# A change to a kernel

A Trainium2 kernel in Tile for eight cores. Each change is traced through the code before it is run; then its result is given, and at the end why.

## The inputs

From the reference program:

~~~python
kernel_name = 'mk_xattn_ffn_d1_seqx_r8_0a059a'
~~~

The reference program's inputs, by name, type and shape, before any split over the cores:

~~~text
x: bfloat16 [4, 256, 256]
ctx_1024: bfloat16 [4, 256, 128]
L0_xattn_in_proj_w: bfloat16 [256, 128]
L0_xattn_conv_w: bfloat16 [256, 4]
L0_xattn_conv_b: bfloat16 [256]
L0_xattn_x_proj_w: bfloat16 [40, 256]
L0_xattn_dt_proj_w: bfloat16 [256, 8]
L0_xattn_dt_proj_b: bfloat16 [256]
L0_xattn_A_log: bfloat16 [256, 16]
L0_xattn_D: bfloat16 [256]
L0_ffn_Wg: bfloat16 [256, 8]
L0_ffn_w1: bfloat16 [8, 256, 1024]
L0_ffn_w2: bfloat16 [8, 1024, 256]
~~~

## The kernel

This version passes the check below.

~~~python
from concourse import mybir
import concourse.bass as bass
ALU = mybir.AluOpType
ACT = mybir.ActivationFunctionType
ENG = mybir.EngineType
BF = mybir.dt.bfloat16
F32 = mybir.dt.float32
RG = [list(range(8))]
AX = mybir.AxisListType.X
def input_shard_spec():
    batch = ("core_b", "hbm")
    return {
        "x": (batch, None, None),
        "ctx_1024": (batch, None, None),
        "L0_xattn_dt_proj_w": ("core_a", None),
        "L0_xattn_dt_proj_b": ("core_a",),
        "L0_xattn_A_log": ("core_a", None),
        "L0_xattn_D": ("core_a",),
        "L0_ffn_w1": (("core_a", "core_b", "hbm"), None, None),
        "L0_ffn_w2": (("core_a", "core_b", "hbm"), None, None),
    }
NCH = 2
CAP = 320.0
EPS = 1e-5
CHUNKS = [(0, 64), (64, 64), (128, 64), (192, 64)]
WIDTHS = [128, 64, 32, 32]
GROUPS = [(s, t) for s in range(4) for t in (0, 8)]
def kernel(tc, ins, outs):
    nc = tc.nc
    with tc.sbuf_pool(name="sb", bufs=1) as sb, tc.sbuf_pool(name="wk", bufs=2) as wk, tc.psum_pool(name="ps", bufs=1) as ps, tc.tile_pool(name="dram", bufs=1, space=bass.MemoryType.DRAM) as dram:
        ev = [sb.tile([128, 2, 8, 64], BF, name="ev0"), sb.tile([128, 8, 2, 64], BF, name="ev1")]
        rl = [sb.tile([128, 8, n], F32, name=f"rl{c}") for c, n in enumerate((20, 10))]
        red = [sb.tile([128, 8, n], BF, name=f"red{i}") for i, n in enumerate(WIDTHS)]
        fin = [sb.tile([128, 8, n], BF, name=f"fin{i}") for i, n in enumerate(WIDTHS)]
        with tc.collective(replica_groups=RG, shared_outs=[t[:] for t in ev + rl + red + fin], sems=14) as cc:
            with tc.manual_schedule(engines={ENG.PE, ENG.DVE, ENG.Activation, ENG.Pool, ENG.SP}):
                body(tc, nc, ins, outs[0], sb, wk, ps, dram, cc, ev, rl, red, fin)
def body(tc, nc, ins, out, sb, wk, ps, dram, cc, ev, rl, red, fin):
    x, ctx = ins["x"], ins["ctx_1024"]
    V, S, T, P = nc.vector, nc.scalar, nc.tensor, nc.gpsimd
    ident = sb.tile([128, 128], BF, name="ident")
    ones = sb.tile([128, 256], BF, name="ones")
    V.memset(ones[:], 1.0)
    P.affine_select(out=ident[:], in_=ones[:, 0:128], compare_op=ALU.is_equal, fill=0.0, base=0, pattern=[[-1, 128]], channel_multiplier=1)
    x2w = [sb.tile([128, 3, 64], BF, name=f"x2w{s}") for s in range(2)]
    sqw = [sb.tile([128, 3, 64], BF, name=f"sqw{s}") for s in range(2)]
    x2b = sb.tile([128, 2, 64], BF, name="x2b")
    sqb = sb.tile([128, 2, 64], BF, name="sqb")
    x2 = [t[:, 1, :] for t in x2w] + [x2b[:, k, :] for k in range(2)]
    sq = [t[:, 1, :] for t in sqw] + [sqb[:, k, :] for k in range(2)]
    for s in range(2):
        V.memset(sqw[s][:, 0:3:2, :], 0.0)
    ctx_sb = sb.tile([128, 2, 128], BF, name="ctx_sb")
    nc.sync.dma_start(out=ctx_sb[:], in_=ctx[0].rearrange("(t p) d -> p t d", p=128))
    ip = sb.tile([128, 2, 128], BF, name="ip")
    nc.sync.dma_start(out=ip[:], in_=ins["L0_xattn_in_proj_w"].rearrange("(t p) d -> p t d", p=128))
    cw = sb.tile([128, 2, 4], BF, name="cw")
    nc.sync.dma_start(out=cw[:], in_=ins["L0_xattn_conv_w"].rearrange("(t p) k -> p t k", p=128))
    al = sb.tile([128, 16], BF, name="al")
    nc.sync.dma_start(out=al[:], in_=ins["L0_xattn_A_log"][:, :])
    xp = sb.tile([40, 256], BF, name="xp")
    nc.sync.dma_start(out=xp[:], in_=ins["L0_xattn_x_proj_w"][:, :])
    dtw = sb.tile([128, 8], BF, name="dtw")
    nc.sync.dma_start(out=dtw[:], in_=ins["L0_xattn_dt_proj_w"][:, :])
    cb = sb.tile([128, 2], BF, name="cb")
    nc.sync.dma_start(out=cb[:], in_=ins["L0_xattn_conv_b"].rearrange("(t p) -> p t", p=128))
    dtb = sb.tile([128, 1], BF, name="dtb")
    nc.sync.dma_start(out=dtb[:], in_=ins["L0_xattn_dt_proj_b"].rearrange("(p o) -> p o", o=1))
    dv = sb.tile([128, 1], BF, name="dv")
    nc.sync.dma_start(out=dv[:], in_=ins["L0_xattn_D"].rearrange("(p o) -> p o", o=1))
    xf = sb.tile([128, 2, 256], BF, name="xf")
    nc.sync.dma_start(out=xf[:], in_=x[0].rearrange("(t p) d -> p t d", p=128))
    w1 = sb.tile([128, 2, 1024], BF, name="w1")
    for q in range(2):
        nc.sync.dma_start(out=w1[:, :, q * 512:(q + 1) * 512], in_=ins["L0_ffn_w1"][0].rearrange("(t p) f -> p t f", p=128)[:, :, q * 512:(q + 1) * 512])
    wg = sb.tile([128, 2, 8], BF, name="wg")
    nc.sync.dma_start(out=wg[:], in_=ins["L0_ffn_Wg"].rearrange("(t p) k -> p t k", p=128))
    w2 = sb.tile([128, 8, 256], BF, name="w2")
    nc.sync.dma_start(out=w2[:], in_=ins["L0_ffn_w2"][0].rearrange("(t p) d -> p t d", p=128))
    S.preload_act_table_set("natural_log_exp_and_others")
    an = sb.tile([128, 16], BF, name="an")
    S.activation(an[:], al[:], ACT.Exp)
    S.preload_act_table_set("silu_and_others")
    def keep_busy(n):
        wps = ps.tile([128, 256], F32, name="wps", tag="out", bufs=2)
        for _ in range(n):
            T.matmul(wps[:], ones[:, 0:128], ones[:], start=True, stop=True)
    pidt = nc.tensor.partition_id()
    keep_busy(4)
    pid = nc.vector.partition_id()
    cwf = sb.tile([128, 8], F32, name="cwf")
    dg = sb.tile([128, 8, 128], BF, name="dg")
    cen = sb.tile([128, 128], BF, name="cen")
    V.memset(cen[:], 1.0 / 256)
    ncen = sb.tile([128, 128], BF, name="ncen")
    V.memset(ncen[:], -1.0 / 256)
    xin = sb.tile([128, 2, 4 + 256], BF, name="xin")
    V.memset(xin[:, :, 0:4], 0.0)
    wgx = sb.tile([128, 2, 9], BF, name="wgx")
    V.memset(wgx[:], 1.0 / 256)
    epsc = sb.tile([128, 2], F32, name="epsc")
    V.memset(epsc[:, 0:1], EPS)
    V.memset(epsc[:, 1:2], -0.5)
    onesf = sb.tile([128, 8], F32, name="onesf")
    V.memset(onesf[:], 1.0)
    zb = sb.tile([128, 9, 16], BF, name="zb")
    zc = zb[:, 0:8, 15]
    P.memset(zb[:], 0.0)
    P.affine_select(out=zc, in_=ones[:, 0:8], compare_op=ALU.is_ge, fill=0.0, base=0, pattern=[[-16, 8]], channel_multiplier=1)
    P.affine_select(out=zc, in_=zc, compare_op=ALU.is_ge, fill=0.0, base=15, pattern=[[16, 8]], channel_multiplier=-1)
    zf = zb[:].rearrange("p e t -> p (e t)")
    for s in range(2):
        P.memset(x2w[s][:, 0:3:2, :], 0.0)
    same, other, ust, ustf, upper = [sb.tile([128, 128], BF, name=n) for n in ("same", "other", "ust", "ustf", "upper")]
    xo = sb.tile([128, 2], BF, name="xo")
    yo = sb.tile([128, 4], BF, name="yo")
    P.memset(yo[:], 0.0)
    P.memset(xo[:], 0.0)
    P.memset(same[:], 0.0)
    for o in range(2):
        P.memset(same[64 * o:64 * o + 64, 64 * o:64 * o + 64], 1.0)
    P.tensor_tensor(other[:], ones[:, 0:128], same[:], op=ALU.subtract)
    P.affine_select(out=ust[:], in_=same[:], compare_op=ALU.is_gt, fill=0.0, base=0, pattern=[[1, 128]], channel_multiplier=-1)
    P.affine_select(out=ustf[:], in_=ones[:, 0:128], compare_op=ALU.is_gt, fill=0.0, base=0, pattern=[[1, 128]], channel_multiplier=-1)
    P.memset(upper[:, 0:64], 0.0)
    P.memset(upper[:, 64:128], 1.0)
    dA, db, hh = [], [], []
    for s, (_, w) in enumerate(CHUNKS):
        dA.append(sb.tile([128, 16, w + 2], F32, name=f"dA{s}"))
        db.append(sb.tile([128, 16, w + 2], BF, name=f"db{s}"))
        hh.append(sb.tile([128, 16, w + 2], BF, name=f"hh{s}"))
    sel = sb.tile([128, 128, 16], BF, name="sel")
    selA = sb.tile([128, 128, 16], BF, name="selA")
    idw = ident[:].rearrange("p (e t) -> p t e", t=16).unsqueeze(3).broadcast_to([128, 16, 8, 16])
    for q in range(2):
        r = slice(8 * q, 8 * q + 8)
        P.tensor_tensor(selA[:, 64 * q:64 * q + 64].rearrange("p (t e) n -> p t e n", e=8), idw[:, r], an[:].unsqueeze(1).unsqueeze(1).broadcast_to([128, 8, 8, 16]), op=ALU.mult)
    idc = sb.tile([128, 128], BF, name="idc")
    V.tensor_tensor(idc[:], ident[:], cen[:], op=ALU.subtract)
    eA, eB = [sb.tile([128, 4], BF, name=n) for n in ("eA", "eB")]
    P.memset(eA[:], 0.0)
    P.memset(eB[:], 0.0)
    V.tensor_copy(sel[:, 0:64].rearrange("p (t e) n -> p t e n", e=8), idw[:, 0:8])
    pt = ps.tile([128, 256], BF, name="pt", tag="pre", bufs=2)
    for t in range(2):
        T.transpose(pt[:, t * 128:(t + 1) * 128], ctx_sb[:, t, :], ident[:])
    cT = sb.tile([128, 256], BF, name="cT")
    V.tensor_copy(cT[:], pt[:])
    keep_busy(1)
    pip = ps.tile([128, 256], BF, name="pip", tag="pre", bufs=2)
    for t in range(2):
        T.transpose(pip[:, t * 128:(t + 1) * 128], ip[:, t, :], ident[:])
    V.tensor_copy(cwf[:], cw[:].rearrange("p t k -> p (t k)"))
    ipT = sb.tile([128, 256], BF, name="ipT")
    V.tensor_copy(ipT[:], pip[:])
    V.tensor_scalar(dg[:, 0, :], ident[:], cwf[:, 0:1], None, op0=ALU.mult)
    keep_busy(2)
    pxi = [ps.tile([128, 256], F32, name=f"pxi{t}", tag="bc", bufs=3) for t in range(2)]
    for t in range(2):
        T.matmul(pxi[t][:], ipT[:, t * 128:(t + 1) * 128], cT[:], start=True, stop=True)
    for i in range(1, 4):
        V.tensor_scalar(dg[:, i, :], ident[:], cwf[:, i:i + 1], None, op0=ALU.mult)
    V.tensor_copy(xin[:, 0, 4:132], pxi[0][:, 0:128])
    V.tensor_copy(xin[:, 0, 132:], pxi[0][:, 128:256])
    S.copy(xin[:, 1, 4:], pxi[1][:])
    for i in range(4, 8):
        V.tensor_scalar(dg[:, i, :], ident[:], cwf[:, i:i + 1], None, op0=ALU.mult)
    px = ps.tile([128, 2, 40], BF, name="px", tag="pre", bufs=2)
    for t in range(2):
        T.transpose(px[:, t, :], xp[:, t * 128:(t + 1) * 128], ident[0:40, 0:40])
    pd = ps.tile([8, 128], BF, name="pd", tag="pre", bufs=2)
    T.transpose(pd[:], dtw[:], ident[:])
    xr = sb.tile([128, 256], BF, name="xr")
    dd = sb.tile([128, 128], BF, name="dd")
    dvf = sb.tile([128, 1], F32, name="dvf")
    dtbf = sb.tile([128, 1], F32, name="dtbf")
    pu = [ps.tile([128, 256], F32, name=f"pu{t}", tag=("out", "y")[t], bufs=2 - t) for t in range(2)]
    u = sb.tile([128, 2, 256], BF, name="u")
    wdt = sb.tile([128, 2, 128], BF, name="wdt")
    xpr = sb.tile([128, 2, 2, 8, 16], BF, name="xpr")
    pdt = ps.tile([128, 2, 128], F32, name="pdt", tag="bc", bufs=3)
    for t in range(2):
        for l0, w in ((0, 128), (128, 128)) if t == 0 else ((0, 256),):
            for k in range(4):
                T.matmul(pu[t][:, l0:l0 + w], dg[:, t * 4 + k, :], xin[:, t, l0 + k + 1:l0 + k + 1 + w], start=(k == 0), stop=(k == 3))
        S.activation(u[:, t, :], pu[t][:], ACT.Silu, bias=cb[:, t:t + 1])
    dtT = sb.tile([8, 128], BF, name="dtT")
    V.tensor_copy(dtT[:], pd[:])
    V.tensor_copy(dtbf[:], dtb[:])
    for t in range(2):
        T.matmul(pdt[:, t, :], xp[0:8, t * 128:(t + 1) * 128], dtT[:], start=True, stop=True)
    S.preload_act_table_set("natural_log_exp_and_others")
    for t in range(2):
        V.tensor_copy(xpr[:, t], px[:, t, 8:40].rearrange("p (j n) -> p j n", j=2).unsqueeze(2).broadcast_to([128, 2, 8, 16]))
    V.tensor_copy(wdt[:], pdt[:])
    keep_busy(1)
    pxt = ps.tile([128, 256], BF, name="pxt", tag="pre", bufs=2)
    for t in range(2):
        T.transpose(pxt[:, t * 128:(t + 1) * 128], xf[:, t, bass.ds((pidt // 4) * 128, 128)], ident[:])
    xT = sb.tile([128, 256], BF, name="xT")
    pdl = ps.tile([128, 256], F32, name="pdl", tag="out", bufs=2)
    for t in range(2):
        T.matmul(pdl[:], wdt[:, t, :], u[:, t, :], start=(t == 0), stop=(t == 1))
    pbc = ps.tile([128, 2, 256], F32, name="pbc", tag="y", bufs=1)
    for j in range(2):
        for t in range(2):
            T.matmul(pbc[:, j, :], xpr[:, t, j].rearrange("p a n -> p (a n)"), u[:, t, :], start=(t == 0), stop=(t == 1))
    vb = sb.tile([128, 256], F32, name="vb")
    dl = sb.tile([128, 256], BF, name="dl")
    du = sb.tile([128, 256], BF, name="du")
    uo = sb.tile([128, 256], BF, name="uo")
    bc = sb.tile([128, 2, 256], BF, name="bc")
    parts = [slice(0, 64), slice(128, 256), slice(64, 128)]
    def half(c):
        return parts[c]
    def delta_s(c):
        S.activation(vb[:, half(c)], vb[:, half(c)], ACT.Exp)
        S.activation(vb[:, half(c)], vb[:, half(c)], ACT.Ln, bias=1.0)
    def delta_l(c):
        V.scalar_tensor_tensor(dl[:, half(c)], pdl[:, half(c)], dtbf[:], vb[:, half(c)], op0=ALU.add, op1=ALU.max)
    def delta_u(c):
        V.tensor_tensor(du[:, half(c)], dl[:, half(c)], uo[:, half(c)], op=ALU.mult)
    w1c = sb.tile([128, 2, 1024], BF, name="w1c")
    center_ev = []
    def center(t, q, tag="pre", bufs=2):
        pc = ps.tile([128, 512], F32, name="pc", tag=tag, bufs=bufs)
        T.matmul(pc[:], idc[:], w1[:, t, q * 512:(q + 1) * 512], start=True, stop=False)
        T.matmul(pc[:], ncen[:], w1[:, 1 - t, q * 512:(q + 1) * 512], start=False, stop=True)
        center_ev.append((w1c[:, t, q * 512:(q + 1) * 512], pc[:]))
    zr = sb.tile([128, 1], F32, name="zr")
    nzr = sb.tile([128, 1], F32, name="nzr")
    zm = sb.tile([128, 1], F32, name="zm")
    zn = sb.tile([128, 256], F32, name="zn")
    sz = sb.tile([128, 256], F32, name="sz")
    st = sb.tile([128, 6], F32, name="st")
    mv = sb.tile([128, 2], F32, name="mv")
    P.tensor_copy(sel[:, 64:128].rearrange("p (t e) n -> p t e n", e=8), idw[:, 8:16])
    for s in range(4):
        P.memset(dA[s][:, :, 0:2], 0.0)
        P.memset(db[s][:, :, 0:2], 0.0)
    V.tensor_copy(xT[:], pxt[:])
    V.tensor_copy(xr[:].unsqueeze(1), xf[:, bass.ds(pid // 4, 1), :])
    V.tensor_scalar(vb[:], pdl[:], dtbf[:], 30.0, op0=ALU.add, op1=ALU.min)
    delta_s(0)
    delta_s(2)
    V.tensor_copy(uo[:].unsqueeze(1), u[:, bass.ds(pid // 4, 1), :])
    V.bn_stats(st[:], xr[:])
    V.bn_aggr(mv[:], st[:])
    center(0, 0)
    S.copy(*center_ev.pop())
    center(1, 0)
    delta_l(0)
    V.tensor_copy(dvf[:], dv[:])
    delta_u(0)
    delta_l(2)
    V.tensor_copy(bc[:, 0, :], pbc[:, 0, :])
    pys, hcs, pdus, yms = {}, {}, {}, {}
    def gr(g):
        s, t0 = GROUPS[g]
        l0, w = CHUNKS[s]
        return s, t0, 8, l0, w
    def bc_dA(g):
        s, t0, nt, l0, w = gr(g)
        tag, bufs = ("out", 2) if g == 5 else ("bc", 3)
        pdb = ps.tile([128, nt, w], F32, name="pdb", tag=tag, bufs=bufs)
        for t in range(t0, t0 + nt):
            T.matmul(pdb[:, t - t0, :], selA[:, t * 8:(t + 1) * 8, :].rearrange("p e n -> p (e n)"), dl[:, l0:l0 + w], start=True, stop=True)
        return pdb
    def ex_dA(g, pdb):
        s, t0, nt, l0, w = gr(g)
        S.activation(dA[s][:, t0:t0 + nt, 2:], pdb[:], ACT.Exp, scale=-1.0)
    def bc_du(g):
        s, t0, nt, l0, w = gr(g)
        tag, bufs = ("out", 2) if g == 5 else ("bc", 3)
        pdu = ps.tile([128, nt, w], F32, name="pdu", tag=tag, bufs=bufs)
        for t in range(t0, t0 + nt):
            T.matmul(pdu[:, t - t0, :], sel[:, t * 8:(t + 1) * 8, :].rearrange("p e n -> p (e n)"), du[:, l0:l0 + w], start=True, stop=True)
        pdus[g] = pdu
    def ev_du(g):
        s, t0, nt, l0, w = gr(g)
        d = wk.tile([128, nt, w], BF, name="dub", bufs=3)
        S.copy(d[:], pdus[g][:])
        pdus[g] = d
    def bm(g, eng=V):
        s, t0, nt, l0, w = gr(g)
        eng.tensor_tensor(db[s][:, t0:t0 + nt, 2:], pdus[g][:] if g < 5 else pdus[g], bc[:, 0, l0:l0 + w].unsqueeze(1).broadcast_to([128, nt, w]), op=ALU.mult)
    def spread_du():
        dud = dram.tile([2, 128, 64], BF, name="dud")
        nc.sync.dma_start(out=dud[:].rearrange("c p l -> p c l"), in_=du[:, 128:256].rearrange("p (c l) -> p c l", c=2))
        for c, t0 in ((0, 8), (1, 0)):
            n = 16 - t0
            d = sb.tile([128, n, 64], BF, name=f"dus{c}")
            nc.sync.dma_start(out=d[:], in_=dud[c].rearrange("(e t) l -> e t l", t=16)[:, t0:16].unsqueeze(1).broadcast_to([8, 16, n, 64]))
            for k in range(n // 8):
                pdus[5 + c + k] = d[:, 8 * k:8 * k + 8]
    def scan(g):
        s, t0, nt, l0, w = gr(g)
        r = slice(t0, t0 + nt)
        V.tensor_tensor_scan(hh[s][:, r, :].rearrange("p t l -> p (t l)"), dA[s][:, r, :].rearrange("p t l -> p (t l)"), db[s][:, r, :].rearrange("p t l -> p (t l)"), 0.0, ALU.mult, ALU.add)
    def carry(g):
        s, t0, nt, _, _ = gr(g)
        wp = CHUNKS[s - 1][1] + 2
        P.tensor_copy(db[s][:, t0:t0 + nt, 1:2], hh[s - 1][:, t0:t0 + nt, wp - 1:wp])
    def cm(g, eng):
        s, t0, nt, l0, w = gr(g)
        hc = wk.tile([128, nt, w], BF, name="hc", bufs=4)
        eng.tensor_tensor(hc[:], hh[s][:, t0:t0 + nt, 2:], bc[:, 1, l0:l0 + w].unsqueeze(1).broadcast_to([128, nt, w]), op=ALU.mult)
        hcs[g] = hc
    def ysum(g):
        s, t0, nt, l0, w = gr(g)
        if t0 == 0:
            pys[s] = ps.tile([128, w], F32, name="py", tag="y", bufs=1)
            T.matmul(pys[s][:], dd[:], uo[:, l0:l0 + w], start=True, stop=False)
        for t in range(t0, t0 + nt):
            T.matmul(pys[s][:], zf[:, 15 - t:143 - t], hcs[g][:, t - t0, :], start=False, stop=(t == 15))
    every = [ev[0][:, s] for s in range(2)] + [ev[1][:, :, k] for k in range(2)]
    def finish_ym(s):
        l0, w = CHUNKS[s]
        ym = wk.tile([128, w], F32, name="ym")
        V.tensor_tensor(ym[:], pys[s][:], sz[:, l0:l0 + w], op=ALU.mult)
        yms[s] = ym
    def finish_x2(s, eng):
        l0, w = CHUNKS[s]
        xs = x2[s]
        eng.tensor_tensor(xs, yms[s][:], xT[:, l0:l0 + w], op=ALU.add)
        inc = cc.remote_dma_broadcast_einops(every[s], xs, remote_sem=cc.sems[s], repeat="R p f -> S p R f")
        cc.wait_inc(cc.sems[s], inc, acquire=[every[s]])
    hs = [sb.tile([128, 8, 256], BF, name=f"hs{s}") for s in range(2)]
    hsb = sb.tile([128, 8, 4, 128], BF, name="hsb")
    def rhs(s, t):
        return every[s][:, 4 * t:4 * t + 4]
    def relu(dst, src, eng):
        if eng == "A":
            S.activation(dst, src, ACT.Relu)
        else:
            V.tensor_scalar(dst, src, 0.0, None, op0=ALU.max)
    def up(s, fp, eng="A", tag="pre", mid=None):
        ph = ps.tile([128, 2, 4, 64], F32, name="ph", tag=tag, bufs={"pre": 2, "bc": 3}[tag])
        for j in range(2):
            f = 2 * fp + j
            for t in range(2):
                T.matmul(ph[:, j], w1c[:, t, f * 128:(f + 1) * 128], rhs(s, t), start=(t == 0), stop=(t == 1))
            if mid and j == 0:
                mid()
        if s < 2:
            dst = hs[s][:, 2 * fp:2 * fp + 2, :].rearrange("p f (b l) -> p f b l", b=4)
        else:
            dst = hsb[:, 2 * fp:2 * fp + 2, :, 64 * (s - 2):64 * (s - 1)]
        if eng:
            relu(dst, ph[:], eng)
        return dst, ph[:]
    def down(s, bp, po, f0=0, f1=8):
        for f in range(f0, f1):
            T.matmul(po, hs[s][:, f, 128 * bp:128 * bp + 128], w2[:, f, :], start=(f == 0), stop=(f == 7))
    mask = [sb.tile([128, 4, 1], BF, name=f"mask{c}") for c in range(2)]
    gall = sb.tile([128, 4, 1], F32, name="gall")
    pls = [sb.tile([128, n], F32, name=f"pls{c}") for c, n in enumerate((20, 10))]
    wgh = sb.tile([128, 9], BF, name="wgh")
    def plog(c):
        pl = ps.tile([128, 20 - 10 * c], F32, name="pl", tag="y", bufs=1)
        for k in range(2 - c):
            win = bass.ds(((pidt + 1) % 2) * 64, 128)
            xk, sk = [(w[k][:].rearrange("p a l -> p (a l)")[:, win] if c == 0 else b[:].rearrange("p a l -> p (a l)")) for w, b in ((x2w, x2b), (sqw, sqb))]
            T.matmul(pl[:, 10 * k:10 * k + 9], xk, wgh[:], start=True, stop=True)
            T.matmul(pl[:, 10 * k + 9:10 * k + 10], sk, cen[:, 0:1], start=True, stop=True)
        S.copy(pls[c][:], pl[:])
    def share(c):
        inc = cc.remote_dma_broadcast_einops(rl[c][:], pls[c][:], remote_sem=cc.sems[12 + c], repeat="R p f -> S p R f")
        cc.wait_inc(cc.sems[12 + c], inc, acquire=[rl[c][:]])
    rmk = [sb.tile([128, 4, 1], F32, name=f"rmk{c}") for c in range(2)]
    kept = sb.tile([128, 4, 1], F32, name="kept")
    mk = [mask[0][:], kept[:]]
    rt, mx, var, ex = [[sb.tile([128, 4, n], F32, name=f"{m}{c}") for c in range(2)] for m, n in (("rt", 10), ("mx", 8), ("var", 1), ("ex", 8))]
    rth = sb.tile([128, 2, 2, 20], F32, name="rth")
    def own(tile):
        return tile[:, :, bass.ds(pid, 1)]
    def total_logits(c):
        if c == 0:
            V.tensor_tensor(rth[:].rearrange("p b o n -> p (b o) n"), rl[0][:, 0:4, :], rl[0][:, 4:8, :], op=ALU.add)
            V.tensor_tensor(rt[0][:].rearrange("p (b k) n -> p b (k n)", b=2), rth[:, :, 0, :], rth[:, :, 1, :], op=ALU.add)
        else:
            V.tensor_tensor(rt[1][:], rl[1][:, 0:4, :], rl[1][:, 4:8, :], op=ALU.add)
    def top2(c):
        v = var[c]
        V.tensor_tensor(v[:], rt[c][:, :, 8:9], rt[c][:, :, 8:9], op=ALU.mult)
        V.max(mx[c][:, 0, :], rt[c][:, 0, 0:8])
        V.max(mx[c][:, 1, :], rt[c][:, 1, 0:8])
        V.tensor_tensor(v[:], rt[c][:, :, 9:10], v[:], op=ALU.subtract)
        V.max(mx[c][:, 2, :], rt[c][:, 2, 0:8])
        V.max(mx[c][:, 3, :], rt[c][:, 3, 0:8])
        V.tensor_scalar(v[:], v[:], 0.0, EPS, op0=ALU.max, op1=ALU.add)
        V.tensor_tensor(mask[c][:], own(rt[c]), mx[c][:, :, 1:2], op=ALU.is_ge)
        V.tensor_tensor(ex[c][:], rt[c][:, :, 0:8], mx[c][:, :, 0:1].broadcast_to([128, 4, 8]), op=ALU.subtract)
    def rstd_ffn(c, mid=None):
        S.activation(var[c][:], var[c][:], ACT.Ln)
        if mid:
            mid()
        S.activation(var[c][:], var[c][:], ACT.Exp, scale=-0.5)
    def softmax_in(c):
        V.tensor_tensor(ex[c][:], ex[c][:], var[c][:].broadcast_to([128, 4, 8]), op=ALU.mult)
        V.tensor_tensor(rmk[c][:], var[c][:], mk[c], op=ALU.mult)
    def softmax_exp(c):
        S.activation(ex[c][:], ex[c][:], ACT.Exp)
    def softmax_out(c, dst, mid=None):
        sm = wk.tile([128, 4, 1], F32, name="sm")
        V.tensor_reduce(sm[:], ex[c][:], AX, ALU.add)
        if mid:
            mid()
        V.tensor_tensor(rmk[c][:], own(ex[c]), rmk[c][:], op=ALU.mult)
        V.reciprocal(sm[:], sm[:])
        V.tensor_tensor(dst, rmk[c][:], sm[:], op=ALU.mult)
    gf = [sb.tile([128, 4, 1], F32, name=f"gf{c}") for c in range(2)]
    cumA, cumB = [sb.tile([128, 4], F32, name=n) for n in ("cumA", "cumB")]
    def countA():
        V.tensor_tensor_scan(cumA[:], onesf[:, 0:4], mask[0][:].rearrange("p b o -> p (b o)"), 0.0, ALU.mult, ALU.add)
        V.tensor_copy(eA[:, 1:4], cumA[:, 0:3])
        ends = cumA[:, 1:4:2]
        P.tensor_copy(xo[0:64, :], ends[0:64])
        P.tensor_copy(xo[64:128, 1:2], ends[64:128, 0:1])
        P.tensor_copy(yo[0:64, :].rearrange("p (a o) -> p a o", o=2), ends[0:64].unsqueeze(2).broadcast_to([64, 2, 2]))
        P.tensor_copy(yo[64:128, 1:3], ends[64:128, 0:1].broadcast_to([64, 2]))
        P.tensor_copy(yo[64:128, 3:4], ends[64:128, 1:2])
    def countB():
        V.tensor_tensor_scan(cumB[:], onesf[:, 0:4], mask[1][:].rearrange("p b o -> p (b o)"), 0.0, ALU.mult, ALU.add)
        V.tensor_copy(eB[:, 1:4], cumB[:, 0:3])
    def capacity():
        pp = ps.tile([128, 2, 4], F32, name="pp", tag="y", bufs=1)
        mA, mB = [mask[c][:].rearrange("p b o -> p (b o)") for c in range(2)]
        pairs = lambda t: t[:, 0:4:2].unsqueeze(2).broadcast_to([128, 2, 2])
        steps = [(ust[:], mA), (same[:], eA[:]), (other[:], xo[:].unsqueeze(2).broadcast_to([128, 2, 2])), (upper[:], pairs(mB)), (ones[:, 0:128], pairs(eB))], [(ones[:, 0:128], yo[:]), (ustf[:], mB), (ones[:, 0:128], eB[:])]
        for c in range(2):
            for k, (lhs, rhs_) in enumerate(steps[c]):
                T.matmul(pp[:, c, :], lhs, rhs_, start=(k == 0), stop=(k == len(steps[c]) - 1))
        return pp
    def keep(pp, c, dst, src):
        V.scalar_tensor_tensor(dst, pp[:, c, :].unsqueeze(2), CAP, src, op0=ALU.is_lt, op1=ALU.mult)
    b0 = bc_dA(0)
    ex_dA(0, b0)
    bc_du(0)
    b1 = bc_dA(1)
    ex_dA(1, b1)
    S.copy(bc[:, 1, :], pbc[:, 1, :])
    bm(0)
    delta_u(2)
    V.tensor_scalar(dd[:], ident[:], dvf[:], None, op0=ALU.mult)
    P.tensor_tensor(zr[:], mv[:, 1:2], epsc[:, 0:1], op=ALU.add)
    P.tensor_tensor(zr[:], zr[:], epsc[:, 1:2], op=ALU.pow)
    P.tensor_scalar(nzr[:], zr[:], -1.0, None, op0=ALU.mult)
    P.tensor_tensor(zm[:], mv[:, 0:1], zr[:], op=ALU.mult)
    P.tensor_scalar(zn[:], xr[:], mv[:, 0:1], zr[:], op0=ALU.subtract, op1=ALU.mult)
    scan(0)
    bc_du(1)
    ev_du(1)
    b2 = bc_dA(2)
    bc_du(2)
    ex_dA(2, b2)
    bm(1)
    S.activation(sz[:], xr[:], ACT.Exp, scale=nzr[:], bias=zm[:])
    S.activation(sz[:], sz[:], ACT.Ln, bias=1.0)
    S.activation(sz[:], sz[:], ACT.Exp, scale=-1.0)
    b3 = bc_dA(3)
    center(0, 1)
    ev_du(2)
    delta_s(1)
    keep_busy(3)
    bc_du(3)
    ev_du(3)
    S.copy(*center_ev.pop(0))
    S.copy(*center_ev.pop(0))
    ex_dA(3, b3)
    keep_busy(2)
    scan(1)
    cm(0, P)
    carry(2)
    P.tensor_tensor(sz[:], sz[:], zn[:], op=ALU.mult)
    carry(3)
    ysum(0)
    keep_busy(3)
    cm(1, V)
    bm(2)
    delta_l(1)
    ysum(1)
    bm(3, P)
    finish_ym(0)
    center(1, 1, "y", 1)
    delta_u(1)
    finish_x2(0, V)
    spread_du()
    pg = ps.tile([128, 2, 8], F32, name="pg", tag="pre", bufs=2)
    for t in range(2):
        T.matmul(pg[:, t, :], idc[:], wg[:, t, :], start=True, stop=False)
        T.matmul(pg[:, t, :], ncen[:], wg[:, 1 - t, :], start=False, stop=True)
    b4 = bc_dA(4)
    S.copy(wgx[:, :, 0:8], pg[:])
    S.copy(*center_ev.pop())
    ex_dA(4, b4)
    bc_du(4)
    ev_du(4)
    up(0, 0)
    b5 = bc_dA(5)
    scan(2)
    cm(2, P)
    scan(3)
    up(0, 1)
    ex_dA(5, b5)
    carry(4)
    ysum(2)
    carry(5)
    P.tensor_tensor(sq[0], x2[0], x2[0], op=ALU.mult)
    cm(3, V)
    ysum(3)
    up(0, 2, tag="bc")
    b6 = bc_dA(6)
    up(0, 3)
    ex_dA(6, b6)
    bm(4)
    scan(4)
    finish_ym(1)
    V.tensor_copy(wgh[:].unsqueeze(1), wgx[:, bass.ds(pid // 4, 1), :])
    finish_x2(1, V)
    cm(4, P)
    po = [ps.tile([128, 2, 256], F32, name=f"po{a}", tag="out", bufs=2) for a in range(2)]
    bm(5)
    bm(6)
    V.tensor_tensor(sq[1], x2[1], x2[1], op=ALU.mult)
    scan(5)
    carry(6)
    bm(7, P)
    b7 = bc_dA(7)
    ex_dA(7, b7)
    down(0, 0, po[0][:, 0])
    plog(0)
    share(0)
    down(0, 1, po[0][:, 1])
    carry(7)
    cm(5, P)
    scan(6)
    up(1, 0)
    ysum(4)
    up(1, 1, tag="bc")
    up(1, 2)
    ysum(5)
    scan(7)
    cm(6, P)
    finish_ym(2)
    finish_x2(2, P)
    P.tensor_tensor(sq[2], x2[2], x2[2], op=ALU.mult)
    up(1, 3, tag="bc")
    ysum(6)
    cm(7, V)
    ysum(7)
    down(1, 0, po[1][:, 0])
    total_logits(0)
    top2(0)
    rstd_ffn(0)
    finish_ym(3)
    finish_x2(3, V)
    V.tensor_tensor(sq[3], x2[3], x2[3], op=ALU.mult)
    plog(1)
    share(1)
    softmax_in(0)
    softmax_exp(0)
    countA()
    down(1, 1, po[1][:, 1])
    softmax_out(0, gall[:])
    up(2, 0)
    r21 = up(2, 1, "", tag="bc")
    total_logits(1)
    top2(1)
    rstd_ffn(1, mid=lambda: relu(*r21, "A"))
    countB()
    up(2, 2)
    cap = [capacity()]
    up(2, 3, tag="bc")
    late = up(3, 0, "")
    keep(cap[0], 0, gf[0][:], gall[:])
    keep(cap[0], 1, kept[:], mask[1][:])
    cs0 = sb.tile([128, 2, 2, 256], BF, name="cs0")
    cs1 = sb.tile([128, 4, 256], BF, name="cs1")
    NQ = 4
    pieces = [None, [0, 1], [2], [3]]
    def send(i):
        if i == 0:
            src = cs0[:].rearrange("p k b d -> p (k b d)")
        else:
            src = cs1[:, pieces[i][0]:pieces[i][-1] + 1, :].rearrange("p b d -> p (b d)")
        inc = cc.remote_dma_broadcast_einops(red[i][:], src.rearrange("p (s f) -> p s f", s=8), remote_sem=cc.sems[4 + i], rearrange="R p S f -> S p R f")
        cc.wait_inc(cc.sems[4 + i], inc, acquire=[red[i][:]])
    def residual(i):
        n = WIDTHS[i]
        tag, bufs = pf_tags[i]
        pf = ps.tile([128, n], F32, name="pf", tag=tag, bufs=bufs)
        if i == 0:
            slot, off = (pidt // 4) * 4 + (pidt % 2) * 2 + (pidt % 4) // 2, 0
        elif n == 64:
            slot, off = ((pidt % 4) // 2) * 4 + pidt // 4 + pieces[i][0], (pidt % 2) * 64
        else:
            slot, off = (pidt // 4) * 4 + pieces[i][0], (pidt % 4) * 32
        src = ev[1][:].rearrange("p r c l -> p r (c l)") if i else ev[0][:].rearrange("p k (r o) l -> p (k r) (o l)", o=2)
        T.matmul(pf[:], src[:, bass.ds(slot, 1), :].rearrange("p o l -> p (o l)"), ident[:] if i == 0 else ident[:, bass.ds(off, n)], start=True, stop=(i == 0))
        return pf
    def gather(i, fo):
        inc = cc.remote_dma_broadcast_einops(fin[i][:], fo[:], remote_sem=cc.sems[4 + NQ + i], repeat="R p f -> S p R f")
        cc.wait_inc(cc.sems[4 + NQ + i], inc, acquire=[fin[i][:]])
    def total(i):
        pf = residual(i)
        for r in range(8):
            T.matmul(pf[:], ident[:], red[i][:, r, :], start=False, stop=(r == 7))
        fo = sb.tile([128, WIDTHS[i]], BF, name=f"fo{i}")
        V.tensor_copy(fo[:], pf[:])
        gather(i, fo)
    pf_tags = [("y", 1), ("pre", 2), ("pre", 2), ("out", 2)]
    def down1(b, h0=0, h1=256):
        tag, bufs = (("out", 2), ("out", 2), ("bc", 3), ("bc", 3))[b]
        po = ps.tile([128, h1 - h0], F32, name="po1", tag=tag, bufs=bufs)
        for f in range(8):
            T.matmul(po[:], hsb[:, f, b, :], w2[:, f, h0:h1], start=(f == 0), stop=(f == 7))
        return po
    def gate(dst, src, g, eng):
        if eng == "A":
            S.activation(dst, src, ACT.Copy, scale=g)
        else:
            V.tensor_scalar(dst, src, g, None, op0=ALU.mult)
    def gate1(b, src, eng, h0=0, h1=256):
        gate(cs1[:, b, h0:h1], src, gf[1][:, b, :], eng)
    for k, eng in enumerate("AV"):
        for bp in range(2):
            gate(cs0[:, k, bp], po[k][:, bp], gf[0][:, 2 * bp + k, :], eng)
    send(0)
    softmax_in(1)
    relu(*late, "V")
    softmax_exp(1)
    up(3, 1, tag="bc")
    up(3, 2)
    up(3, 3, tag="bc")
    pf0 = residual(0)
    p0 = down1(0)
    softmax_out(1, gf[1][:])
    rs = sb.tile([128, 128], F32, name="rs")
    V.tensor_reduce(rs[:], red[0][:].rearrange("p r f -> p f r"), AX, ALU.add)
    fo0 = sb.tile([128, 128], BF, name="fo0")
    V.tensor_tensor(fo0[:], rs[:], pf0[:], op=ALU.add)
    gather(0, fo0)
    p1 = down1(1)
    gate1(0, p0[:], "A")
    gate1(1, p1[:], "A")
    send(1)
    p2 = down1(2)
    gate1(2, p2[:], "A")
    send(2)
    p3 = down1(3, 0, 192)
    gate1(3, p3[:], "A", 0, 192)
    p4 = down1(3, 192, 256)
    gate1(3, p4[:], "V", 192, 256)
    send(3)
    total(1)
    for s in range(2):
        for o in range(2):
            nc.sync.dma_start(out=out[o:4:2, 64 * s:64 * s + 64, :].rearrange("b l d -> l b d"), in_=fin[0][:].rearrange("p r f -> p (r f)")[64 * o:64 * o + 64, 512 * s:512 * s + 512].rearrange("p (b d) -> p b d", b=2))
    total(2)
    nc.sync.dma_start(out=out[0:2, 128:256, :].rearrange("b l d -> l b d"), in_=fin[1][:].rearrange("p r f -> p (r f)").rearrange("p (b d) -> p b d", d=256))
    total(3)
    nc.sync.dma_start(out=out[2, 128:256, :], in_=fin[2][:].rearrange("p r f -> p (r f)"))
    nc.sync.dma_start(out=out[3, 128:256, :], in_=fin[3][:].rearrange("p r f -> p (r f)"))
~~~

## The check

Each version is built for the chip and then run in the instruction-level simulator with its race detector on. The run must end, and the outputs must be finite and agree with the reference within bounds. A version can fail by a data race, a semaphore race, a deadlock, NaN or inf, wrong values, a read of memory that it has not written, or a refusal by the build. The simulator fills memory that was never written with NaN and refuses most reads of bytes that still belong to an earlier tile. Tile gives a tile its slot at its first write; tiles of one tag take their slots in the order in which the code first writes them, while other ready work may be reordered; a deadlock over slots is found when the kernel is built.

## Change 1, to the kernel above

~~~diff
--- before.py
+++ after.py
@@ -508,8 +508,8 @@
     carry(5)
     P.tensor_tensor(sq[0], x2[0], x2[0], op=ALU.mult)
     cm(3, V)
+    up(0, 2, tag="bc")
     ysum(3)
-    up(0, 2, tag="bc")
     b6 = bc_dA(6)
     up(0, 3)
     ex_dA(6, b6)
@@ -521,8 +521,8 @@
     cm(4, P)
     po = [ps.tile([128, 2, 256], F32, name=f"po{a}", tag="out", bufs=2) for a in range(2)]
     bm(5)
+    V.tensor_tensor(sq[1], x2[1], x2[1], op=ALU.mult)
     bm(6)
-    V.tensor_tensor(sq[1], x2[1], x2[1], op=ALU.mult)
     scan(5)
     carry(6)
     bm(7, P)
@@ -546,29 +546,30 @@
     finish_x2(2, P)
     P.tensor_tensor(sq[2], x2[2], x2[2], op=ALU.mult)
     up(1, 3, tag="bc")
+    down(1, 0, po[1][:, 0], 0, 2)
     ysum(6)
     cm(7, V)
     ysum(7)
-    down(1, 0, po[1][:, 0])
-    total_logits(0)
-    top2(0)
-    rstd_ffn(0)
+    down(1, 0, po[1][:, 0], 2, 8)
     finish_ym(3)
     finish_x2(3, V)
     V.tensor_tensor(sq[3], x2[3], x2[3], op=ALU.mult)
     plog(1)
     share(1)
+    total_logits(0)
+    top2(0)
+    rstd_ffn(0)
+    countA()
     softmax_in(0)
     softmax_exp(0)
-    countA()
     down(1, 1, po[1][:, 1])
-    softmax_out(0, gall[:])
     up(2, 0)
     r21 = up(2, 1, "", tag="bc")
     total_logits(1)
     top2(1)
     rstd_ffn(1, mid=lambda: relu(*r21, "A"))
     countB()
+    softmax_out(0, gall[:])
     up(2, 2)
     cap = [capacity()]
     up(2, 3, tag="bc")
@@ -632,10 +633,11 @@
     softmax_exp(1)
     up(3, 1, tag="bc")
     up(3, 2)
-    up(3, 3, tag="bc")
+    r33 = up(3, 3, "", tag="bc")
     pf0 = residual(0)
+    softmax_out(1, gf[1][:])
+    relu(*r33, "V")
     p0 = down1(0)
-    softmax_out(1, gf[1][:])
     rs = sb.tile([128, 128], F32, name="rs")
     V.tensor_reduce(rs[:], red[0][:].rearrange("p r f -> p f r"), AX, ALU.add)
     fo0 = sb.tile([128, 128], BF, name="fo0")
~~~

### Trace

1. The hunks in order.
 - H1: `up(0, 2, tag="bc")` goes ahead of `ysum(3)` on PE. It touches a `bc` bank, the `y` bank and `hs[0]`.
 - H2: `sq[1]` goes ahead of `bm(6)` on V. It touches `sqw[1]`.
 - H3: `down(1, 0, ...)` is split into f 0–1 before `ysum(6)` and f 2–7 after `ysum(7)`. It touches `po[1]`, tag `out`.
 - H4: `total_logits(0)`, `top2(0)`, `rstd_ffn(0)` move behind `share(1)`, and `countA()` goes ahead of `softmax_in(0)`.
 - H5: `softmax_out(0, gall[:])` moves behind `countB()`.
 - H6: `up(3, 3)` loses its ACT relu. V does it as `relu(*r33, "V")`, after `softmax_out(1)` and before `down1(0)`.

2. H1: does the `bc` order change? `ysum(3)` allocates nothing, since `pys[1]` came with t0 = 0 in `ysum(2)`. The `bc` first writes run ..., b3, pdu3, b4, pdu4, up(0,2), b6. With three slots up(0,2) takes b3's, which `ex_dA(3, b3)` read earlier on ACT. PE already took `ev[0][:, 0]` in `up(0, 0)`. The relu comes on ACT after `ex_dA(5, b5)`, whose b5 PE wrote before. `ysum(3)` keeps its own `y` bank. Closed.

3. H2: is `x2[1]` written before the square? `finish_x2(1, V)` stands earlier on V. The broadcast only reads `x2[1]`. The reader of `sq[1]` is `plog(0)`, still later. Closed.

4. H3: can the open group lose its partial sum? The first call runs f = 0 (start) and f = 1; the second runs f = 2..7 with stop at 7. By the Trainium skill's PSUM page, a `first_mm` clears bits over its whole bank. Between the calls PE runs only `ysum(6)` and `ysum(7)`, into `py`, tag `y`. `po[1]` is [128, 2, 256] fp32, 2048 bytes, a bank of its own. The next start there is `down(1, 1, ...)`, after f = 7. Bits survive.
 The operands at f = 0, 1 are `hs[1][:, 0:2]`, from `up(1, 0)`, whose ACT relu was traced before. The `out` order stays b5, po0, po1; po1 takes b5's slot, read by `ex_dA(5, b5)` long before.

5. H4: does the later router read or overwrite something? `total_logits(0)` reads `rl[0]`, whose `wait_inc` on `sems[12]` stands in `share(0)`. `share(1)` uses `sems[13]`, `rl[1]` and `pls[1]`, so no count mixes.
 Could the order close a cycle? V is now cm(7), finish_ym(3), finish_x2(3), sq[3], then the router. ACT is relu(1,3), the `pls[1]` copy, Ln, Exp, softmax_exp(0). PE's `plog(1)` needs `py` released by `finish_ym(3)`, earlier on V, and `sq[3]`, also earlier. Nothing before `share(1)` needs router 0. Across cores, `share(0)` precedes all of this everywhere. No cycle.

6. `countA()` before `softmax_in(0)`: it reads `mask[0]`, written by `top2(0)` just before, and fills `eA`, `xo`, `yo`. `softmax_in(0)` reads `mask[0]` without altering it. The zeroed parts of `eA`, `xo`, `yo` come from early P memsets. Closed.

7. H5: do `top2(1)` or `softmax_in` destroy state that `softmax_out(0)` needs? `rt, mx, var, ex` are lists of two tiles, and `rmk` too, so c = 1 touches others. `sm` has two slots. `gall` is first read in `keep(cap[0], 0, gf[0][:], gall[:])`, later on V. `capacity()` needs `countB()`, which now precedes `softmax_out(0)`, and not `gall`. `softmax_exp(0)` precedes `relu(2, 0)` on ACT and depends only on V's `softmax_in(0)`. Closed.

8. H6: who fills `hsb[:, 6:8, :, 64:128]` before `down1(0)` reads f = 6, 7? `relu(*r33, "V")` does, and it stands before `p0 = down1(0)` in the text. A V `max` from fp32 PSUM into bf16 SBUF is legal, the same form as `relu(*late, "V")`.
 Can V stall? `softmax_out(1)` needs ACT's `softmax_exp(1)`, issued before relu(3,1) and fed by `softmax_in(1)` on V earlier. The `red[0]` reduce comes after the relu, so no remote wait blocks it.
 Slots of `bc`: r21, up(2,3), up(3,1), r33, p2, p3, p4. p4 takes r33's slot, after `down1(0)` already needed that relu. p2 takes up(2,3)'s and p3 up(3,1)'s, both read on ACT. `pf0` takes `y` from `pp`, freed by the two `keep` calls. Closed.

9. No fault was found; no new tile or semaphore appears. The riskiest access is the open `po[1]` group across `ysum(6)`, closed by the `y` tag of `py`. Next is the late relu, closed by its place before `p0 = down1(0)`. The forecast is that the version passes.

Verdict before the run: it passes the check (chance of passing: 95 in 100).

### Result

The version passed the check.

## Why change 1 passed

A near version read memory that it had not written, or went out of bounds:

~~~text
concourse.bass_interp.WorkerFailure: Worker process crashed during simulation: 1 (exit code 1), 2 (exit code 1), 3 (exit code 1), 4 (exit code 1), 5 (exit code 1), 6 (exit code 1), 7 (exit code 1), 8 (exit code 1)
Worker 1 raised RuntimeError: Attempt to read data for sbuf tensor hsb_364 (id: 99) accessed memory that's partially uninitialized
(The other workers' errors are in this exception's `raised`, and on stderr.)
~~~

From that version to this one:

~~~diff
--- before.py
+++ after.py
@@ -636,7 +636,7 @@
     r33 = up(3, 3, "", tag="bc")
     pf0 = residual(0)
-    p0 = down1(0)
     softmax_out(1, gf[1][:])
     relu(*r33, "V")
+    p0 = down1(0)
     rs = sb.tile([128, 128], F32, name="rs")
     V.tensor_reduce(rs[:], red[0][:].rearrange("p r f -> p f r"), AX, ALU.add)
~~~

The most fragile place is `hsb` around `down1(0)`. `r33 = up(3, 3, "", tag="bc")` passes an empty engine, so it only fills PSUM. The bytes `hsb[:, 6:8, :, 64:128]` come solely from `relu(*r33, "V")`.

`down1(0)` reads `hsb[:, f, 0, :]` for f = 0 to 7. Here the relu is traced first, so the matmuls at f = 6 and 7 get a writer to depend on.

The near version differs only in tracing `p0 = down1(0)` before that relu. No write to those bytes then precedes the read, and its message says `hsb_364` was "partially uninitialized". The message names no reader; it is likely the f = 6 matmul. "Partially" fits: columns 0 to 63 at f = 6 had been filled by `up(2, 3, tag="bc")`, columns 64 to 127 by nothing.

The deciding rule, from the code and the message: a read depends only on writes placed before it.

The other moves hold too. The split `down(1, 0, ...)` keeps its sum because `ysum(6)` and `ysum(7)` write a `y` tile, and the Trainium skill's PSUM page limits a `first_mm` clear to its own bank. `softmax_out(0, gall[:])` still precedes the `keep` that reads `gall`.

On a chip. No chip run of this version is shown, and a pass in the simulator leaves that open.

The trace in hindsight. The forecast was right. Step 8 decided it: it asked who fills `hsb[:, 6:8, :, 64:128]` and closed on the relu standing before `p0 = down1(0)`, the order whose reversal the near version's run shows failing.



Recounted: the three `bc` slots give p4 the slot of r33, and `po[1]` takes b5's slot. Step 9 ranked the open `po[1]` group above the late relu; the near run shows what the relu's place prevents. The pass settles, for the build and the simulator, the doubts over router order and cycles in steps 5 and 7.

To carry over. When an evacuation is detached from its producer and moved later, list the exact slice it writes and check that it still stands before every reader of that slice in the code, including readers that need only part of the tile.
